# A change to a kernel

A Trainium2 kernel in raw Bass. Each change is traced through the code before it is run; then its result is given, and at the end why.

## The inputs

From the reference program:

~~~python
kernel_name = 'mk_gnn_resnorm_d4_gnn_r8_18ac4e'
~~~

The reference program's inputs, by name, type and shape:

~~~text
x: float32 [6250, 96]
src: int32 [206250]
dst: int32 [206250]
edge_attr_32: float32 [206250, 32]
L0_gnn_qW: float32 [96, 96]
L0_gnn_kW: float32 [96, 96]
L0_gnn_vW: float32 [96, 96]
L1_gnn_We: float32 [32, 96]
L1_gnn_be: float32 [96]
L1_gnn_W1: float32 [96, 96]
L1_gnn_b1: float32 [96]
L1_gnn_W2: float32 [96, 96]
L1_gnn_b2: float32 [96]
L1_gnn_gamma: float32 [96]
L1_gnn_beta: float32 [96]
L2_gnn_W1_msg: float32 [96, 96]
L2_gnn_W1_edge: float32 [32, 96]
L2_gnn_W1_root: float32 [96, 96]
L2_gnn_b1: float32 [96]
L2_gnn_W2_msg: float32 [96, 96]
L2_gnn_W2_edge: float32 [32, 96]
L2_gnn_W2_root: float32 [96, 96]
L2_gnn_b2: float32 [96]
L3_gnn_W: float32 [96, 96]
L3_gnn_att_src: float32 [96]
L3_gnn_att_dst: float32 [96]
L3_gnn_bias: float32 [96]
~~~

## The kernel

This version passes the check below. Parts that the changes do not touch are left out, as marked.

~~~python
from contextlib import ExitStack
import numpy as np
import concourse.bass as bass
from concourse import mybir
F32 = mybir.dt.float32
BF16 = mybir.dt.bfloat16
I32 = mybir.dt.int32
U16 = mybir.dt.uint16
ALU = mybir.AluOpType
ACT = mybir.ActivationFunctionType
AX_X = mybir.AxisListType.X
P = 128
K = 4
U = 4
CH = P * K
G = 7
# ... lines 17 to 25 left out
def loop(eng, n, body, last_apart=False, apart=1):
    for i in range(n):
        body(i)
class Steps:
    def __init__(self, sem, names):
        self.sem, self.names = sem, list(names)
    def give(self, instruction, name):
        assert name in self.names
        instruction.then_inc(self.sem, 1)
    def wait(self, eng, name, it, back=0):
        n, at = len(self.names), self.names.index(name) + 1
        wait_count(eng, self.sem, it, n, at - back * n)
def wait_count(eng, sem, it, per, plus):
    if isinstance(it, int):
        if it * per + plus > 0:
            eng.wait_ge(sem, it * per + plus)
    else:
        assert FIRST_PASS[0] * per + plus > 0
        eng.wait_ge(sem, it * per + plus)
        if id(eng) in PASSED:
            eng.sem_inc(PASSED[id(eng)], 1)
# ... lines 47 to 52 left out
def build(nc, t, n_nodes, n_edges, D, DE):
    NT, NCH = padded_sizes(n_nodes, n_edges)
    NG = NT // G
    NROW = NT * P
    EP = NCH * CH
    EC = EP // P
# ... lines 59 to 76 left out
    HW = D + 2
    DN = D + 1
    NTL = NCH * K
    RG = 6
    assert NTL <= 4 * 512
    assert TROW % P == 0 and D % HEADS == 0 and NT <= P and CH == 512
    def scratch(name, shape, dt=F32):
        return nc.dram_tensor(name, shape, dt, kind="Internal").ap()
# ... lines 85 to 89 left out
    scan_out0 = scratch("scan_out0", (EP0, PAY))
    x_tab = scratch("x_tab", (NROW, D))
    h_tab = scratch("h_tab", (NROW, HW))
    keep_row = scratch("keep_row", (EP,), BF16)
# ... lines 94 to 100 stand in the diff
        return ap1d.rearrange("(a n) -> a n", a=1).to_broadcast([parts, n])
    with ExitStack() as top:
        for eng, name in ((nc.sync, "passed_sp"), (nc.gpsimd, "passed_pool")):
            PASSED[id(eng)] = top.enter_context(nc.semaphore(name))
        row_got = [top.enter_context(nc.semaphore(f"row_got{g}")) for g in range(G)]
        out_stored = top.enter_context(nc.semaphore("out_stored"))
        edge_got = [top.enter_context(nc.semaphore(f"edge_got{i}")) for i in range(RG)]
        edge_got_before = [0] * RG
        node_got = [top.enter_context(nc.semaphore(f"node_got{i}")) for i in range(2)]
        node_got_before = [0, 0]
        starts_put = top.enter_context(nc.semaphore("starts_put"))
        def keepb(name, shape, dt=F32):
            return top.enter_context(nc.sbuf_tensor(name, shape, dt))
        X = keepb("X", [P, NT, D])
        R = keepb("R", [P, NT, D])
        ident = keepb("ident", [P, P])
        ones_f = keepb("ones_f", [1, P])
        eps_col = keepb("eps_col", [P, 1])
# ... lines 119 to 122 left out
        sum_idx = keepb("sum_idx", [P, NT], I32)
# ... lines 124 to 127 left out
        src_tcols = keepb("src_tcols", [P, NTL + U * K], I32)
# ... lines 129 to 131 left out
        end0_idx = keepb("end0_idx", [P, NT], I32)
        asrc = keepb("asrc", [P, NT])
        adst = keepb("adst", [P, NT])
        w96 = {n: keepb("w_" + n, [D, D]) for n in
# ... lines 136 to 142 stand in the diff
                self.name, self.group, self.used = name, group, []
            def __enter__(self):
                self.ctx = ExitStack()
                self.ctx.__enter__()
# ... lines 147 to 151 left out
            def sb(self, n, shape, dt=F32):
                return self.ctx.enter_context(nc.sbuf_tensor(f"{self.name}_{n}", shape, dt))
            def ps(self, n, shape):
                return self.ctx.enter_context(nc.psum_tensor(f"{self.name}_{n}", shape, F32))
            def sem(self, n):
                if self.group and not n.startswith("g"):
                    key = f"{self.group}_{n}"
                    if key not in group_sems:
                        group_sems[key] = top.enter_context(nc.semaphore(key))
# ... lines 161 to 163 left out
            def steps(self, n, names):
                return Steps(self.sem(n), names)
            def block(self):
                return self.ctx.enter_context(nc.Block())
        def dve_layernorm(e, V, it, y, d, sq, s1, s2, out, y_step, act, out_free=lambda: None):
# ... lines 169 to 182 left out
            V.give(e.tensor_tensor(out, d, s1[:, :].unsqueeze(2).to_broadcast([P, G, D]), ALU.mult), "ln_out")
            V.wait(e, "ln_out", it)
        LN = ["ln_sum", "ln_mean", "ln_cent", "ln_sq", "ln_var", "ln_rstd", "ln_out"]
        def act_std(e, A, V, it, s2):
            V.wait(e, "ln_var", it)
            A.give(e.activation(s2[:, :], s2[:, :], ACT.Sqrt, bias=eps_col[:, 0:1], scale=1.0 / D), "ln_std")
        def pe_transpose_group(e, T, TP, src, it, name):
            for g in range(G):
                ins = e.transpose(TP[0:D, g * P:(g + 1) * P], src[:, g, :], ident[:, :])
            T.give(ins, name)
        with Phase("prep", group="prep") as ph:
# ... lines 194 to 202 left out
            prev = ph.sb("prev", [P, 1])
# ... lines 204 to 217 left out
            before = ph.sb("before", [P, NT])
# ... lines 219 to 221 left out
            xT = ph.sb("xT", [D, G * P])
# ... lines 223 to 225 left out
            TP = ph.ps("TP", [P, SC])
# ... lines 227 to 230 left out
            s_ld, s_x, s_qkv, s_w, s_first = (ph.sem(n) for n in ("ld", "x", "qkv", "w", "first"))
            s_q, s_kv, s_z = ph.sem("q"), ph.sem("kv"), ph.sem("z")
            p_io, p_set, p_ident, p_node, p_mat, p_tail = (ph.sem("p_" + n) for n in ("io", "set", "ident", "node", "mat", "tail"))
            t_tr, t_mm, t_f = ph.sem("t_tr"), ph.sem("t_mm"), ph.sem("t_f")
            a_xT, a_tab, a_ff, a_row, a_le, a_cnt = (ph.sem("a_" + n) for n in ("xT", "tab", "ff", "row", "le", "cnt"))
            s_v, s_prev, s_st = ph.sem("v"), ph.sem("prev"), ph.sem("st")
            s_ready, s_fwd, s_up, s_cross, s_back, s_low = (ph.sem(n) for n in ("ready", "fwd", "up", "cross", "back", "low"))
            s_src, s_rel, s_keep, s_int, s_last, s_turn = (ph.sem(n) for n in ("src", "rel", "keep", "int", "last", "turn"))
# ... lines 239 to 241 left out
            assert NCH <= 512 and G * CH <= NT * D
            loads = [(src_cols[:, 0:NCH * K], t["src_cols"]), (src_tcols[:, 0:NTL], t["src_tcols"])]
            for n, key in (("W1", "L1_gnn_W1"), ("W2", "L1_gnn_W2"), ("W1_msg", "L2_gnn_W1_msg"), ("W1_root", "L2_gnn_W1_root"),
                           ("W2_msg", "L2_gnn_W2_msg"), ("W2_root", "L2_gnn_W2_root"), ("W", "L3_gnn_W")):
# ... lines 246 to 254 stand in the diff
            def pairs(buf, lo, n, y):
                v = buf[:, lo:lo + n].rearrange("p (b h y) -> p b h y", h=2, y=y)
                return v[:, :, 0, :], v[:, :, 1, :]
            with nc.Block() as block:
                @block.sync
                def _(e):
                    e.dma_start(raw[0][:, :], t["sort_src"]).then_inc(s_ld, 16)
# ... lines 262 to 579 left out
            keep_b = ph.sb("keep_b", [P, EC], BF16)
# ... lines 581 to 583 left out
            s_ld, s_first, s_pe, s_le, s_row, s_cnt, s_f = (ph.sem(n) for n in ("ld", "first", "pe", "le", "row", "cnt", "f"))
# ... lines 585 to 599 left out
                def _(e):
                    e.wait_ge(s_first, 1)
                    e.matmul(firsts_ps[:, 0:NCH0], ones_f[:, :], first_f[:, :], start=True, stop=True).then_inc(s_pe, 1)
                @block.gpsimd
                def _(e):
                    for q in range(NT):
                        e.wait_ge(s_row, q // G + 1)
                        if q >= G:
                            e.wait_ge(s_cnt, q - G + 1)
                        e.indirect_dma_start(got_i[:, q % G, :], None, src_rows,
                                             bass.IndirectOffsetOnAxis(row_i[:, q:q + 1], axis=0)).then_inc(s_g[q % G], 16)
# ... lines 611 to 666 left out
            s_init = ph.sem("init")
# ... lines 668 to 680 left out
            def after(e, sem, count):
                if count > 0:
                    e.wait_ge(sem, count)
# ... lines 684 to 702 left out
                def _(e):
                    for c in range(NCH0):
                        u = c % U
                        after(e, v_pay, c - U + 1)
                        for k in range(K):
                            e.indirect_dma_start(got[u][:, k, :], None, kv_tab,
                                                 bass.IndirectOffsetOnAxis(dst_c[:, c * K + k:c * K + k + 1], axis=0)).then_inc(s_g[u], 16)
# ... lines 710 to 812 left out
            sq = ph.sb("sq", [P, G, D])
            s1, s2 = ph.sb("s1", [P, G]), ph.sb("s2", [P, G])
            xo = ph.sb("xo", [P, G, D])
            V = ph.steps("V", ["den", "rden", "res", "x2", "y"] + LN + ["biased"])
            A = ph.steps("A", ["ln_std"])
# ... lines 818 to 821 left out
            v_idx = ph.sem("own")
# ... lines 823 to 825 left out
                def _(e):
                    e.wait_ge(s_z, 1)
                    e.dma_start(adst_lin.rearrange("(p r) d -> p (r d)", p=P), zero[:, :]).then_inc(s_zd, 16)
                    e.wait_ge(s_zd, 16)
                @block.gpsimd
                def _(e):
                    for it in range(NG):
                        V.wait(e, "res", it, 2)
                        for g in range(G):
                            e.indirect_dma_start(agg[it % 2][:, g, :], None, scan_out0,
                                                 bass.IndirectOffsetOnAxis(end0_idx[:, it * G + g:it * G + g + 1], axis=0)).then_inc(s_g[it % 2], 16)
# ... lines 837 to 880 left out
                        V.give(e.tensor_tensor(xo[:, :, :], X[:, bass.ds(it * G, G), :], rows["be"][:, :].unsqueeze(1).to_broadcast([P, G, D]), ALU.add), "biased")
                    loop(e, NG, body)
                @block.scalar
                def _(e):
                    def body(it):
                        act_std(e, A, V, it, s2)
                        V.wait(e, "biased", it)
                        e.dma_start(x_tab[bass.ds(it * (G * P), G * P), :].rearrange("(g p) d -> p g d", p=P), xo[:, :, :]).then_inc(s_o, 16)
                    loop(e, NG, body)
                    e.wait_ge(s_o, 16 * NG)
        for i in range(2):
            node_got_before[i] += 16 * G * len(range(i, NG, 2))
        def after(e, sem, count):
            if count > 0:
                e.wait_ge(sem, count)
# ... lines 896 to 912 left out
                s_init = ph.sem("init")
# ... lines 914 to 917 left out
                t_attr, a_relu = ph.sem("t_attr"), ph.sem("a_msg")
# ... lines 919 to 951 left out
                    def _(e):
                        for c in range(NCH):
                            after(e, v_add, c - RG + 1)
                            for k in range(K):
                                e.indirect_dma_start(got[c % RG][:, k, :], None, x_tab,
                                                     bass.IndirectOffsetOnAxis(src_cols[:, c * K + k:c * K + k + 1], axis=0)).then_inc(edge_got[c % RG], 16)
# ... lines 958 to 1013 left out
                        def _(e):
                            for c in range(NCH):
                                e.wait_ge(v_add, c + 1)
                                e.activation(emsg[c % 3][:, :, :], emsg[c % 3][:, :, :], ACT.Relu).then_inc(a_relu, 1)
# ... lines 1018 to 1042 left out
        def cols_of(it):
            return slice(it * G * P, (it + 1) * G * P)
        def tiles_of(it):
            return slice(it * G, (it + 1) * G)
# ... lines 1047 to 1065 left out
            v_h, v_bn, v_gain = ph.sem("v_h"), ph.sem("v_bn"), ph.sem("v_gain")
            carried, s_carried, v_carry = ph.sb("carried", [P, 3, D]), ph.sem("carried"), ph.sem("v_carry")
            t_tr, t_m1, t_m2 = ph.sem("t_tr"), ph.sem("t_m1"), ph.sem("t_m2")
            a_hT, a_r1, a_h2, a_std = ph.sem("a_hT"), ph.sem("a_r1"), ph.sem("a_h2"), ph.sem("a_std")
            with nc.Block() as block:
                @block.gpsimd
                def _(e):
                    gather_ends(e, agg, scan_out, s_g, v_h)
                @block.sync
                def _(e):
                    e.dma_start(carried[:, :, :], carried_rows.to_broadcast([P, 3, D])).then_inc(s_carried, 16)
# ... lines 1077 to 1148 left out
                sq = p2.sb("sq", [P, G, D])
                s1, s2 = p2.sb("s1", [P, G]), p2.sb("s2", [P, G])
# ... lines 1151 to 1154 left out
                t_turn, t_tr, t_mm = p2.sem("t_tr"), p2.sem("t_mm"), p2.sem("t_f")
# ... lines 1156 to 1216 left out
                        def normal(it):
                            e.wait_ge(a_std, it + 1)
                            e.reciprocal(s2[:, :], s2[:, :]).then_inc(v_x, 1)
                            e.wait_ge(v_x, 2 * it + 1)
                            e.tensor_tensor(X[:, tiles_of(it), :], d[it % 2][:, :, :], s2[:, :].unsqueeze(2).to_broadcast([P, G, D]), ALU.mult).then_inc(v_x, 1)
# ... lines 1222 to 1231 left out
                    def _(e):
                        for it in range(NG):
                            e.wait_ge(a_tab, it + 1)
                            e.dma_start(x_tab[cols_of(it), :].rearrange("(g p) d -> p g d", p=P), tab[it % 2][:, :, :]).then_inc(s_st[it % 2], 16)
                        for i in range(2):
                            e.wait_ge(s_st[i], 16 * len(range(i, NG, 2)))
# ... lines 1238 to 1240 left out
        with Phase("n4", group="node") as ph:
            agg, both, conv, tab = ([ph.sb(f"{n}{i}", [P, G, D]) for i in range(2)] for n in ("agg", "both", "conv", "tab"))
# ... lines 1243 to 1245 left out
            s_st = [ph.sem(n) for n in ("a_r1", "a_h2")]
            v_sum, v_conv = ph.sem("v_h"), ph.sem("v_bn")
            carried, s_carried, v_carry = ph.sb("carried", [P, 3, D]), ph.sem("carried"), ph.sem("v_carry")
            t_tr, t_mm, a_xT, a_tab = ph.sem("t_tr"), ph.sem("t_m1"), ph.sem("a_hT"), ph.sem("a_std")
            with nc.Block() as block:
                @block.gpsimd
                def _(e):
                    gather_ends(e, agg, scan_out, s_g, v_sum)
# ... lines 1254 to 1292 left out
                def _(e):
                    e.dma_start(carried[:, :, :], carried_rows.to_broadcast([P, 3, D])).then_inc(s_carried, 16)
                    for it in range(NG):
                        e.wait_ge(a_tab, it + 1)
                        e.dma_start(x_tab[cols_of(it), :].rearrange("(g p) d -> p g d", p=P), tab[it % 2][:, :, :]).then_inc(s_st[it % 2], 16)
                    for i in range(2):
                        e.wait_ge(s_st[i], 16 * len(range(i, NG, 2)))
        for i in range(2):
            node_got_before[i] += 16 * G * len(range(i, NG, 2))
# ... lines 1302 to 1458 stand in the diff
            z = ph.sb("z", [BT, P])
            zl = ph.sb("zl", [BT, P])
            own = ph.sb("own", [BT, P])
# ... lines 1462 to 1473 left out
            M = [ph.ps(f"M{s}", [P, CH]) for s in range(2)]
            Z = [ph.ps(f"Z{s}", [P, CH]) for s in range(2)]
            B = [ph.ps(f"B{s}", [P, CH]) for s in range(2)]
# ... lines 1477 to 1483 stand in the diff
            A = [ph.steps(f"A{u}", ["msg", "out"]) for u in range(U)]
            V = [ph.steps(f"V{u}", ["top", "add", "scan"]) for u in range(U)]
            H = ph.steps("H", [f"hold{u}" for u in range(U)] + ["exp"])
# ... lines 1487 to 1494 left out
            def lagging(u, lag):
                v, back = behind(u, lag)
                return v, back + 1
# ... lines 1498 to 1503 stand in the diff
                        e.dma_start(out_c[bass.ds(it * U + (u - 1 - U), 1)].rearrange("a p x -> (a p) x"),
                                    out[v][:, :, :].rearrange("p k d -> p (k d)")).then_inc(s_st[v], 16)
                    def body(it):
                        VB.wait(e, "d", it, 1)
                        e.dma_start(ad_t[:, :], ad_b[bass.ds(it, 1)].rearrange("a t e -> (a t) e")).then_inc(s_row, 16)
                        e.dma_start(neg_t[:, :], neg_b[bass.ds(it, 1)].rearrange("a t e -> (a t) e")).then_inc(s_row, 16)
# ... lines 1510 to 1513 left out
                    for u in range(U):
                        store(NI, u)
                    store(NI + 1, 0)
                    for u in range(U):
# ... lines 1518 to 1529 stand in the diff
                        v, back = lagging(u, 1)
                        V[v].wait(e, "scan", it, back)
                        w, back2 = lagging(u, 3)
                        A[w].wait(e, "out", it, back2)
# ... lines 1534 to 1536 left out
                    def step(it, u):
                        s = u % 2
                        v, back = lagging(u, 2)
# ... lines 1540 to 1551 left out
                    def batch(it):
# ... lines 1553 to 1563 left out
                        H.wait(e, "exp", it)
                        e.sem_inc(s_passed, 1)
                        TB.give(e.transpose(WT[:, 0:BT], wd[:, 0, :], ident[0:BT, 0:BT]), "weights")
                    def body(it):
                        if not isinstance(it, int) or it > 0:
# ... lines 1569 to 1575 stand in the diff
                    turn_back(NI + 1, 0)
                @block.vector
                def _(e):
                    e.memset(run[1][:, :], 0.0).then_inc(s_init, 1)
# ... lines 1580 to 1591 stand in the diff
                        x, back3 = lagging(u, 3)
                        A[v].wait(e, "msg", it, back)
                        T[v].wait(e, "fwd", it, back)
                        V[w].wait(e, "scan", it, back2)
                        T[x].wait(e, "back", it, back3)
                        p, q = v % 2, w % 2
                        V[v].give(e.tensor_tensor_scan(run[p][:, :], Z[p][0:HW, :], msg[p][:, :], run[q][:, CH - 1:CH], ALU.mult, ALU.add), "scan")
                    def step(it, u):
                        v, back = lagging(u, 2)
                        if u == 0:
                            TB.wait(e, "weights", it, 1)
                        T[v].wait(e, "fwd", it, back)
                        V[u].give(e.tensor_copy(emsg[u % 2][:, :, DN], WT[:, BT + u * K:BT + (u + 1) * K]), "top")
                        V[u].give(e.tensor_tensor(emsg[u % 2][:, :, 0:DN], hold[:, u * K:(u + 1) * K, 0:DN],
# ... lines 1606 to 1614 stand in the diff
                            VB.wait(e, name, it)
                        wait_count(e, s_row, it, 32, 32)
                        TB.wait(e, "scores", it)
                        op(e.tensor_tensor(z[:, :], ST, ad_t[:, :], ALU.add), "z")
                        op(e.scalar_tensor_tensor(zl[:, :], z[:, :], 0.2, z[:, :], ALU.mult, ALU.max), "leaky")
                        VB.give(e.tensor_tensor_scan(own[:, :], neg_t[:, :], zl[:, :], NEG, ALU.add, ALU.max), "own")
# ... lines 1621 to 1628 left out
                        VB.give(e.tensor_tensor(z[:, :], rm[:, 0:P], neg_t[:, :], ALU.add), "before")
# ... lines 1630 to 1632 left out
                        H.wait(e, "exp", it)
# ... lines 1634 to 1636 left out
                        VB.give(e.tensor_copy(parts[32:32 + BT, :], mid[:, :]), "mid32")
                        VB.give(e.tensor_tensor(parts[64:64 + BT, :], z[:, :], mid[:, :], ALU.subtract), "low")
                    def body(it):
# ... lines 1640 to 1646 stand in the diff
                        step(NI, u)
                    scan(NI + 1, 0)
                @block.scalar
                def _(e):
                    def to_out(it, u):
                        v, back = lagging(u, 1)
# ... lines 1653 to 1655 left out
                    def step(it, u):
                        v, back = lagging(u, 2)
                        T[u].wait(e, "fwd", it, 1)
                        V[v].wait(e, "scan", it, back)
                        A[u].give(e.activation(msg[u % 2][:, :], M[u % 2][0:HW, :], ACT.Copy), "msg")
                        if summed(it, u, 1):
                            to_out(it, u)
                    def body(it):
# ... lines 1664 to 1672 stand in the diff
                    for u in range(U):
                        step(NI, u)
                    to_out(NI + 1, 0)
        with Phase("n7", group="node") as ph:
            agg = [ph.sb(f"agg{i}", [P, G, HW]) for i in range(2)]
# ... lines 1678 to 1681 left out
            own = [ph.sb(f"own{i}", [P, G, D]) for i in range(2)]
# ... lines 1683 to 1685 left out
            sq = [ph.sb(f"sq{i}", [P, G, D]) for i in range(2)]
            s1, s2 = ph.sb("s1", [P, G]), ph.sb("s2", [P, G])
            s_g, got_before, s_o = node_got, list(node_got_before), out_stored
            s_own = ph.sem("own")
            F = ph.steps("V", ["edge_max", "or_none", "top", "edge_z", "own_z"])
            W = ph.steps("H", ["den_edges", "den", "one_over", "share"])
            S = ph.steps("T", ["edges", "sum", "biased"])
            L = ph.steps("AH", ["x", "mean_sum", "mean", "centre"])
            O = ph.steps("O", ["var", "rstd", "out"])
# ... lines 1695 to 1698 left out
                def _(e):
                    for it in range(NG):
                        S.wait(e, "edges", it, 2)
                        for g in range(G):
                            e.indirect_dma_start(agg[it % 2][:, g, :], None, scan_out3,
                                                 bass.IndirectOffsetOnAxis(end_idx[:, it * G + g:it * G + g + 1], axis=0)).then_inc(s_g[it % 2], 16)
# ... lines 1705 to 1737 left out
                        S.give(e.tensor_tensor(y[i][:, :, :], y[i][:, :, :], own[i][:, :, :], ALU.add), "sum")
                        S.wait(e, "sum", it)
                        S.give(e.tensor_tensor(y[i][:, :, :], y[i][:, :, :], rows["bias"][:, :].unsqueeze(1).to_broadcast([P, G, D]), ALU.add), "biased")
# ... lines 1741 to 1750 left out
                        L.give(e.tensor_tensor(d[i][:, :, :], th[i][:, :, :], bc(s1[:, :], D), ALU.subtract), "centre")
                    def variance(it):
                        AS.wait(e, "square", it)
                        O.give(e.tensor_reduce(s2[:, :], sq[it % 2][:, :, :], AX_X, ALU.add), "var")
                    def normal(it):
                        i = it % 2
                        AS.wait(e, "std", it)
                        O.give(e.reciprocal(s2[:, :], s2[:, :]), "rstd")
                        O.wait(e, "rstd", it)
                        O.give(e.tensor_tensor(X[:, it * G:(it + 1) * G, :], d[i][:, :, :], bc(s2[:, :], D), ALU.mult), "out")
# ... lines 1761 to 1788 left out
                    def square(it):
                        L.wait(e, "centre", it)
                        O.wait(e, "var", it, 2)
                        AS.give(e.activation(sq[it % 2][:, :, :], d[it % 2][:, :, :], ACT.Square), "square")
                        O.wait(e, "var", it)
                        AS.give(e.activation(s2[:, :], s2[:, :], ACT.Sqrt, bias=eps_col[:, 0:1], scale=1.0 / D), "std")
# ... lines 1795 to 1821 left out
    n_nodes, D = x.shape
    n_edges, DE = attr.shape
    NT, NCH = padded_sizes(n_nodes, n_edges)
# ... lines 1825 to 1837 left out
        rows = np.full(P * 2048, n_nodes, a.dtype)
# ... lines 1839 to 1855 left out
~~~

## The check

Each version is built for the chip and then run in the instruction-level simulator with its race detector on. The run must end, and the outputs must be finite and agree with the reference within bounds. A version can fail by a data race, a semaphore race, a deadlock, NaN or inf, wrong values, a read of memory that it has not written, or a refusal by the build. The simulator fills memory that was never written with NaN and refuses most reads of bytes that still belong to an earlier tile.

## Change 1, to the kernel above

~~~diff
--- before.py
+++ after.py
@@ -94,7 +94,6 @@
     neg_row = scratch("neg_row", (EP,), BF16)
     ad_row = scratch("ad_row", (EP,))
     adst_lin = scratch("adst_lin", (EP, 1))
-    carry_dram = scratch("carry_dram", (3, P))
     scan_out = scratch("scan_out", (EP + 3 * CHS + 1, D))
     scan_out3 = scratch("scan_out3", (EP + 1, HW))
     def bcast_row(ap1d, parts, n):
@@ -136,7 +135,8 @@
                ("qW", "kW", "vW", "W1", "W2", "W1_msg", "W1_root", "W2_msg", "W2_root", "W")}
         we = {n: keepb("we_" + n, [P, K * D]) for n in ("We", "W1_edge", "W2_edge")}
         cols = {n: keepb("c_" + n, [D, 1]) for n in ("b1", "b2", "gamma", "beta")}
-        rows = {n: keepb("r_" + n, [P, D]) for n in ("be", "l2b1", "l2b2", "att_src", "att_dst", "bias")}
+        rows = {n: keepb("r_" + n, [P, D]) for n in ("be", "l2b1", "l2b2", "bias")}
+        att = keepb("att", [D, 2])
         group_sems = {}
         class Phase:
             def __init__(self, name, group=None):
@@ -246,9 +246,10 @@
                 loads.append((w96[n][:, :], t[key]))
             for n, key in (("b1", "L1_gnn_b1"), ("b2", "L1_gnn_b2"), ("gamma", "L1_gnn_gamma"), ("beta", "L1_gnn_beta")):
                 loads.append((cols[n][:, :], t[key].rearrange("(n a) -> n a", a=1)))
-            for n, key in (("be", "L1_gnn_be"), ("l2b1", "L2_gnn_b1"), ("l2b2", "L2_gnn_b2"), ("att_src", "L3_gnn_att_src"),
-                           ("att_dst", "L3_gnn_att_dst"), ("bias", "L3_gnn_bias")):
+            for n, key in (("be", "L1_gnn_be"), ("l2b1", "L2_gnn_b1"), ("l2b2", "L2_gnn_b2"), ("bias", "L3_gnn_bias")):
                 loads.append((rows[n][:, :], bcast_row(t[key], P, D)))
+            for n, key in enumerate(("L3_gnn_att_src", "L3_gnn_att_dst")):
+                loads.append((att[:, n:n + 1], t[key].rearrange("(n a) -> n a", a=1)))
             for n, key in (("We", "L1_gnn_We"), ("W1_edge", "L2_gnn_W1_edge"), ("W2_edge", "L2_gnn_W2_edge")):
                 for k in range(K):
                     loads.append((we[n][k * DE:(k + 1) * DE, k * D:(k + 1) * D], t[key]))
@@ -1302,157 +1303,150 @@
         edge_pass("e2b", False, neg_row, ALU.add, ALU.max, we["W2_edge"], root=(w96["W2_root"], rows["l2b2"]))
         node_cols.close()
         with Phase("n6", group="node") as ph:
-            agg, both, conv, d, sq, x_new = (ph.sb(n, [P, G, D]) for n in ("agg", "both", "conv", "d", "sq", "x_new"))
+            agg, d, tab = ([ph.sb(f"{n}{i}", [P, G, w]) for i in range(2)] for n, w in (("agg", D), ("d", D), ("tab", HW)))
+            both, conv, sq = (ph.sb(n, [P, G, D]) for n in ("both", "conv", "sq"))
             s1, s2 = ph.sb("s1", [P, G]), ph.sb("s2", [P, G])
-            xT = ph.sb("xT", [D, G * P])
-            tab = ph.sb("tab", [P, G, HW])
-            pr_src, pr_dst = ph.sb("pr_src", [P, G, D]), ph.sb("pr_dst", [P, G, D])
-            starts = ph.sb("starts", [P, G], I32)
-            ad = ph.sb("ad", [P, G])
-            TP = ph.ps("TP", [P, 1024])
-            O = ph.ps("O", [P, 1024])
-            V = ph.steps("V", ["sum", "leaky", "y"] + LN + ["keep"])
-            H = ph.steps("H", ["starts", "times_src", "times_dst", "asrc", "adst", "keep_asrc", "keep_adst"])
-            T = ph.steps("T", ["tr", "mm"])
-            A = ph.steps("A", ["ln_std"])
-            AH = ph.steps("AH", ["xT", "h", "keep_h"])
-            s_g, got_before, s_one, s_o, s_sc = node_got[0], node_got_before[0], ph.sem("one"), ph.sem("o"), starts_put
+            xT = [ph.sb(f"xT{i}", [D, G * P]) for i in range(2)]
+            WT, w_ext = ph.sb("WT", [D, D]), ph.sb("w_ext", [D, HW])
+            TP = [ph.ps(f"TP{i}", [P, 1024]) for i in range(2)]
+            O = [ph.ps(f"O{i}", [P, 1024]) for i in range(2)]
             carried, s_carried, v_carry = ph.sb("carried", [P, 3, D]), ph.sem("carried"), ph.sem("v_carry")
+            s_g, got_before, s_one, s_sc = node_got, list(node_got_before), ph.sem("one"), starts_put
+            s_st = [ph.sem(n) for n in ("o", "own")]
+            v_sum, v_y, v_mean, v_d, v_var, v_x = (ph.sem(n) for n in ("v_h", "V", "v_gain", "v_bn", "H", "T"))
+            t_w, t_tr, t_mm = ph.sem("t_m2"), ph.sem("t_tr"), ph.sem("t_m1")
+            a_w, a_sq, a_std, a_xT, a_ad, a_tab = (ph.sem(n) for n in ("AH", "a_hT", "a_std", "a_r1", "A", "a_h2"))
+            LAG = 3
+            by_tile = lambda o: o[:, 0:G * P].rearrange("p (g c) -> p g c", c=P)
             with nc.Block() as block:
+                @block.gpsimd
+                def _(e):
+                    def ends(it):
+                        after(e, v_sum, it - 1)
+                        for g in range(G):
+                            q = it * G + g
+                            e.indirect_dma_start(agg[it % 2][:, g, :], None, scan_out, bass.IndirectOffsetOnAxis(sum_idx[:, q:q + 1], axis=0)).then_inc(s_g[it % 2], 16)
+                    def starts(it):
+                        e.wait_ge(a_ad, it + 1)
+                        for g in range(G):
+                            q = it * G + g
+                            e.indirect_dma_start(adst_lin, bass.IndirectOffsetOnAxis(start_idx[:, q:q + 1], axis=0), adst[:, q:q + 1],
+                                                 None, bounds_check=EP - 1, oob_is_err=False).then_inc(s_sc, 16)
+                    for it in range(NG + LAG):
+                        if it < NG:
+                            ends(it)
+                        if it >= LAG:
+                            starts(it - LAG)
                 @block.vector
                 def _(e):
-                    def scores(it, back):
-                        at = bass.ds((it - back) * G, G)
-                        wait_count(e, s_sc, it, 16 * G, -16 * G * back)
-                        H.give(e.tensor_scalar(starts[:, :], start_idx[:, at], 1.0, None, ALU.mult), "starts")
-                        AH.wait(e, "h", it, back)
-                        H.give(e.tensor_tensor(pr_src[:, :, :], tab[:, :, 0:D], rows["att_src"][:, :].unsqueeze(1).to_broadcast([P, G, D]), ALU.mult), "times_src")
-                        H.give(e.tensor_tensor(pr_dst[:, :, :], tab[:, :, 0:D], rows["att_dst"][:, :].unsqueeze(1).to_broadcast([P, G, D]), ALU.mult), "times_dst")
-                        H.wait(e, "times_src", it, back)
-                        H.give(e.tensor_reduce(tab[:, :, D + 1], pr_src[:, :, :], AX_X, ALU.add), "asrc")
-                        H.wait(e, "times_dst", it, back)
-                        H.give(e.tensor_reduce(ad[:, :], pr_dst[:, :, :], AX_X, ALU.add), "adst")
-                        H.wait(e, "adst", it, back)
-                        H.give(e.tensor_scalar(asrc[:, at], tab[:, :, D + 1], 1.0, None, ALU.mult), "keep_asrc")
-                        H.give(e.tensor_scalar(adst[:, at], ad[:, :], 1.0, None, ALU.mult), "keep_adst")
-                    def body(it):
-                        wait_count(e, s_g, it, 16 * G, 16 * G + got_before)
+                    def head(it):
+                        i = it % 2
+                        e.wait_ge(s_g[i], got_before[i] + 16 * G * (it // 2 + 1))
                         if it == 0:
                             e.wait_ge(s_carried, 16)
-                        raise_carried(e, agg, carried, it, v_carry)
-                        V.give(e.tensor_tensor(both[:, :, :], agg[:, :, :], R[:, tiles_of(it), :], ALU.add), "sum")
-                        V.wait(e, "sum", it)
-                        V.give(e.scalar_tensor_tensor(conv[:, :, :], both[:, :, :], 0.01, both[:, :, :], ALU.mult, ALU.max), "leaky")
-                        V.wait(e, "leaky", it)
-                        V.give(e.tensor_tensor(conv[:, :, :], conv[:, :, :], X[:, bass.ds(it * G, G), :], ALU.add), "y")
-                        dve_layernorm(e, V, it, conv[:, :, :], d[:, :, :], sq[:, :, :], s1, s2, x_new[:, :, :], "y", A,
-                                      out_free=lambda: T.wait(e, "tr", it, 1))
-                        V.give(e.tensor_scalar(X[:, bass.ds(it * G, G), :], x_new[:, :, :], 1.0, None, ALU.mult), "keep")
-                        if not isinstance(it, int) or it > 0:
-                            scores(it, 1)
-                    e.memset(tab[:, :, D:D + 1], 1.0).then_inc(s_one, 1)
-                    loop(e, NG, body, apart=2)
-                    scores(NG, 1)
+                        raise_carried(e, agg[i], carried, it, v_carry)
+                        e.tensor_tensor(both[:, :, :], agg[i][:, :, :], R[:, tiles_of(it), :], ALU.add).then_inc(v_sum, 1)
+                        e.wait_ge(v_sum, it + 1)
+                        e.scalar_tensor_tensor(conv[:, :, :], both[:, :, :], 0.01, both[:, :, :], ALU.mult, ALU.max).then_inc(v_y, 1)
+                        e.wait_ge(v_y, 2 * it + 1)
+                        e.tensor_tensor(conv[:, :, :], conv[:, :, :], X[:, tiles_of(it), :], ALU.add).then_inc(v_y, 1)
+                    def centre(it):
+                        e.wait_ge(v_y, 2 * it + 2)
+                        e.tensor_reduce(s1[:, :], conv[:, :, :], AX_X, ALU.add).then_inc(v_mean, 1)
+                        e.wait_ge(v_mean, 2 * it + 1)
+                        e.tensor_scalar(s1[:, :], s1[:, :], 1.0 / D, None, ALU.mult).then_inc(v_mean, 1)
+                        e.wait_ge(v_mean, 2 * it + 2)
+                        e.tensor_tensor(d[it % 2][:, :, :], conv[:, :, :], s1[:, :].unsqueeze(2).to_broadcast([P, G, D]), ALU.subtract).then_inc(v_d, 1)
+                    def variance(it):
+                        e.wait_ge(a_sq, it + 1)
+                        after(e, v_x, 2 * it)
+                        e.tensor_reduce(s2[:, :], sq[:, :, :], AX_X, ALU.add).then_inc(v_var, 1)
+                    def normal(it):
+                        e.wait_ge(a_std, it + 1)
+                        e.reciprocal(s2[:, :], s2[:, :]).then_inc(v_x, 1)
+                        e.wait_ge(v_x, 2 * it + 1)
+                        e.tensor_tensor(X[:, tiles_of(it), :], d[it % 2][:, :, :], s2[:, :].unsqueeze(2).to_broadcast([P, G, D]), ALU.mult).then_inc(v_x, 1)
+                    for i in range(2):
+                        e.memset(tab[i][:, :, D:D + 1], 1.0).then_inc(s_one, 1)
+                    head(0)
+                    centre(0)
+                    for it in range(NG):
+                        if it + 1 < NG:
+                            head(it + 1)
+                        variance(it)
+                        if it + 1 < NG:
+                            centre(it + 1)
+                        normal(it)
                 @block.tensor
                 def _(e):
-                    def body(it):
-                        V.wait(e, "ln_out", it)
-                        AH.wait(e, "xT", it, 1)
-                        pe_transpose_group(e, T, TP, x_new, it, "tr")
-                        AH.wait(e, "xT", it)
-                        AH.wait(e, "keep_h", it, 1)
+                    e.transpose(TP[0][0:D, 0:D], w96["W"][:, :], ident[0:D, 0:D]).then_inc(t_w, 1)
+                    e.wait_ge(a_w, 1)
+                    e.matmul(O[0][0:D, 0:2], WT[:, :], att[:, :], start=True, stop=True).then_inc(t_w, 1)
+                    for it in range(NG):
+                        i = it % 2
+                        e.wait_ge(v_x, 2 * it + 2)
+                        after(e, a_xT, it - 1)
                         for g in range(G):
-                            ins = e.matmul(O[:, g * P:g * P + D], xT[:, g * P:(g + 1) * P], w96["W"][:, :], start=True, stop=True)
-                        T.give(ins, "mm")
-                    loop(e, NG, body)
+                            ins = e.transpose(TP[i][0:D, g * P:(g + 1) * P], X[:, it * G + g, :], ident[:, :])
+                        ins.then_inc(t_tr, 1)
+                        e.wait_ge(a_xT, it + 1)
+                        e.wait_ge(a_w, 3)
+                        after(e, a_tab, it - 1)
+                        for g in range(G):
+                            ins = e.matmul(O[i][:, g * P:g * P + HW], xT[i][:, g * P:(g + 1) * P], w_ext[:, :], start=True, stop=True)
+                        ins.then_inc(t_mm, 1)
                 @block.scalar
                 def _(e):
-                    def body(it):
-                        act_std(e, A, V, it, s2)
-                        T.wait(e, "tr", it)
-                        AH.give(e.activation(xT[:, :], TP[0:D, 0:G * P], ACT.Copy), "xT")
-                        T.wait(e, "mm", it)
-                        wait_count(e, s_o, it, 16, 0)
-                        h = O[:, 0:G * P].rearrange("p (g c) -> p g c", c=P)[:, :, 0:D]
-                        H.wait(e, "keep_asrc", it, 1)
-                        AH.give(e.activation(tab[:, :, 0:D], h, ACT.Copy), "h")
-                        AH.give(e.activation(R[:, bass.ds(it * G, G), :], h, ACT.Copy), "keep_h")
-                    loop(e, NG, body)
+                    def square(it):
+                        e.wait_ge(v_d, it + 1)
+                        after(e, v_var, it)
+                        e.activation(sq[:, :, :], d[it % 2][:, :, :], ACT.Square).then_inc(a_sq, 1)
+                    def table(it):
+                        i = it % 2
+                        e.wait_ge(t_tr, it + 1)
+                        after(e, t_mm, it - 1)
+                        e.activation(xT[i][:, :], TP[i][0:D, 0:G * P], ACT.Copy).then_inc(a_xT, 1)
+                        e.wait_ge(t_mm, it + 1)
+                        o = by_tile(O[i])
+                        e.activation(adst[:, tiles_of(it)], o[:, :, D + 1], ACT.Copy).then_inc(a_ad, 1)
+                        if it > 1:
+                            e.wait_ge(s_st[i], 16 * (it // 2))
+                        else:
+                            e.wait_ge(s_one, 2)
+                        e.activation(tab[i][:, :, 0:D], o[:, :, 0:D], ACT.Copy)
+                        e.activation(tab[i][:, :, D + 1], o[:, :, D], ACT.Copy)
+                        e.activation(asrc[:, tiles_of(it)], o[:, :, D], ACT.Copy)
+                        e.activation(R[:, tiles_of(it), :], o[:, :, 0:D], ACT.Copy).then_inc(a_tab, 1)
+                    e.wait_ge(t_w, 1)
+                    e.activation(WT[:, :], TP[0][0:D, 0:D], ACT.Copy).then_inc(a_w, 1)
+                    e.activation(w_ext[:, 0:D], w96["W"][:, :], ACT.Copy).then_inc(a_w, 1)
+                    e.wait_ge(t_w, 2)
+                    e.activation(w_ext[:, D:HW], O[0][0:D, 0:2], ACT.Copy).then_inc(a_w, 1)
+                    square(0)
+                    for it in range(NG):
+                        e.wait_ge(v_var, it + 1)
+                        e.activation(s2[:, :], s2[:, :], ACT.Sqrt, bias=eps_col[:, 0:1], scale=1.0 / D).then_inc(a_std, 1)
+                        if it + 1 < NG:
+                            square(it + 1)
+                        table(it)
                 @block.sync
                 def _(e):
-                    def body(it):
-                        H.wait(e, "asrc", it)
-                        e.dma_start(h_tab[bass.ds(it * (G * P), G * P), :].rearrange("(g p) d -> p g d", p=P), tab[:, :, :]).then_inc(s_o, 16)
                     e.dma_start(carried[:, :, :], carried_rows.to_broadcast([P, 3, D])).then_inc(s_carried, 16)
-                    e.wait_ge(s_one, 1)
-                    loop(e, NG, body)
-                    e.wait_ge(s_o, 16 * NG)
-                @block.gpsimd
-                def _(e):
-                    def scatter(it, back):
-                        H.wait(e, "adst", it, back)
-                        for g in range(G):
-                            e.indirect_dma_start(adst_lin, bass.IndirectOffsetOnAxis(starts[:, g:g + 1], axis=0), ad[:, g:g + 1],
-                                                 None, bounds_check=EP - 1, oob_is_err=False).then_inc(s_sc, 16)
-                    def body(it):
-                        V.wait(e, "sum", it, 1)
-                        for g in range(G):
-                            e.indirect_dma_start(agg[:, g, :], None, scan_out, bass.IndirectOffsetOnAxis(sum_idx[:, it * G + g:it * G + g + 1], axis=0)).then_inc(s_g, 16)
-                        if not isinstance(it, int) or it > 1:
-                            scatter(it, 2)
-                    loop(e, NG, body, apart=2)
-                    scatter(NG, 2)
-                    scatter(NG, 1)
-                    e.wait_ge(s_sc, 16 * G * NG)
-        node_got_before[0] += 16 * G * NG
-        with Phase("d3", group="prep") as ph:
+                    for it in range(NG):
+                        e.wait_ge(a_tab, it + 1)
+                        e.dma_start(h_tab[cols_of(it), :].rearrange("(g p) d -> p g d", p=P), tab[it % 2][:, :, :]).then_inc(s_st[it % 2], 16)
+                    for i in range(2):
+                        e.wait_ge(s_st[i], 16 * len(range(i, NG, 2)))
+        with Phase("e3", group="edge") as ph:
+            NI, BT = NCH // U, U * K
+            s_passed = ph.sem("passed")
             first = ph.sb("first", [P, EC])
             keep_b = ph.sb("keep_b", [P, EC], BF16)
             ad_e = ph.sb("ad_e", [P, EC])
             still = ph.sb("still", [P, EC])
             zeros = ph.sb("zeros", [P, EC])
-            row = ph.sb("row", [1, 3, P])
-            prev = ph.sb("prev", [P, 1])
-            s_ld, s_z, s_v, s_c, s_o = ph.sem("ld"), ph.sem("z"), ph.sem("v"), ph.sem("c"), ph.sem("o")
-            pm = lambda ap: ap.rearrange("(p c) -> p c", p=P)
-            col = lambda ap: ap.rearrange("(p a) -> p a", a=1)
-            with nc.Block() as block:
-                @block.vector
-                def _(e):
-                    e.memset(zeros[:, :], 0.0).then_inc(s_z, 1)
-                    e.memset(row[:, 2, :], 0.0).then_inc(s_z, 1)
-                    e.wait_ge(s_z, 2)
-                    e.wait_ge(s_ld, 32)
-                    e.tensor_tensor_scan(still[:, :], keep_b[:, :], zeros[:, :], 1.0, ALU.mult, ALU.add).then_inc(s_v, 1)
-                    e.tensor_tensor_scan(ad_e[:, :], keep_b[:, :], first[:, :], 0.0, ALU.mult, ALU.add).then_inc(s_v, 1)
-                    e.wait_ge(s_c, 64)
-                    e.tensor_tensor_scan(row[:, 2, 1:P], row[:, 1, 0:P - 1], row[:, 0, 0:P - 1], 0.0, ALU.mult, ALU.add).then_inc(s_v, 1)
-                    e.wait_ge(s_c, 96)
-                    e.wait_ge(s_v, 2)
-                    e.scalar_tensor_tensor(ad_e[:, :], still[:, :], prev[:, 0:1], ad_e[:, :], ALU.mult, ALU.add).then_inc(s_v, 1)
-                @block.sync
-                def _(e):
-                    e.dma_start(first[:, :], adst_lin.rearrange("(p c) d -> p (c d)", p=P)).then_inc(s_ld, 16)
-                    e.dma_start(keep_b[:, :], pm(keep_row)).then_inc(s_ld, 16)
-                    e.wait_ge(s_v, 2)
-                    e.dma_start(col(carry_dram[0, :]), ad_e[:, EC - 1:EC]).then_inc(s_c, 16)
-                    e.dma_start(col(carry_dram[1, :]), still[:, EC - 1:EC]).then_inc(s_c, 16)
-                    e.wait_ge(s_c, 32)
-                    e.dma_start(row[:, 0, :], carry_dram[0:1, :]).then_inc(s_c, 16)
-                    e.dma_start(row[:, 1, :], carry_dram[1:2, :]).then_inc(s_c, 16)
-                    e.wait_ge(s_v, 3)
-                    e.wait_ge(s_c, 64)
-                    e.dma_start(carry_dram[2:3, :], row[:, 2, :]).then_inc(s_c, 16)
-                    e.wait_ge(s_c, 80)
-                    e.dma_start(prev[:, :], col(carry_dram[2, :])).then_inc(s_c, 16)
-                    e.wait_ge(s_v, 4)
-                    e.dma_start(pm(ad_row), ad_e[:, :]).then_inc(s_o, 16)
-                    e.wait_ge(s_o, 16)
-        with Phase("e3", group="edge") as ph:
-            NI, BT = NCH // U, U * K
-            s_passed = ph.sem("passed")
-            idx = [ph.sb(f"idx{u}", [P, K], I32) for u in range(U)]
-            got = [ph.sb(f"got{u}", [P, K, HW]) for u in range(U)]
+            row = ph.sb("row", [1, P])
+            got = [ph.sb(f"got{u}", [P, K, HW]) for u in range(RG)]
             hold = ph.sb("hold", [P, BT, HW])
             ad_t = ph.sb("ad_t", [BT, P])
             neg_t = ph.sb("neg_t", [BT, P], BF16)
@@ -1477,7 +1471,8 @@
             small = ph.ps("small", [P, 512])
             ST, CT, PV = small[0:BT, 0:P], small[0:1, P:P + 2 * BT], small[0:BT, 2 * P:2 * P + 1]
             WT = ph.ps("WT", [P, 512])
-            s_ix, s_init, s_row = ph.sem("ix"), ph.sem("init"), ph.sem("row")
+            s_init, s_row = ph.sem("init"), ph.sem("row")
+            s_keep, s_first, s_spread, v_spread, t_carry = (ph.sem(n) for n in ("mask0", "mask1", "mask2", "v_scan", "t_attr"))
             s_g, got_before = edge_got, list(edge_got_before)
             s_st = [ph.sem(f"st{u}") for u in range(U)]
             T = [ph.steps(f"T{u}", ["fwd", "back"]) for u in range(U)]
@@ -1498,6 +1493,13 @@
             with nc.Block() as block:
                 @block.sync
                 def _(e):
+                    pm = lambda ap: ap.rearrange("(p c) -> p c", p=P)
+                    e.dma_start(keep_b[:, :], pm(keep_row)).then_inc(s_keep, 16)
+                    e.wait_ge(starts_put, 16 * G * NG)
+                    e.dma_start(first[:, :], adst_lin.rearrange("(p c) d -> p (c d)", p=P)).then_inc(s_first, 16)
+                    e.wait_ge(v_spread, 5)
+                    e.dma_start(pm(ad_row), ad_e[:, :]).then_inc(s_spread, 16)
+                    e.wait_ge(s_spread, 16)
                     def store(it, u):
                         v, back = lagging(u, 1)
                         A[v].wait(e, "out", it, back)
@@ -1518,12 +1520,12 @@
                         e.wait_ge(s_st[u], 16 * NI)
                 @block.gpsimd
                 def _(e):
-                    def step(it, u):
-                        wait_count(e, s_ix, it, U, u + 1)
-                        H.wait(e, f"hold{u}", it, 1)
+                    for c in range(NCH):
+                        if c >= RG:
+                            H.wait(e, f"hold{(c - RG) % U}", (c - RG) // U)
                         for k in range(K):
-                            e.indirect_dma_start(got[u][:, k, :], None, h_tab, bass.IndirectOffsetOnAxis(idx[u][:, k:k + 1], axis=0)).then_inc(s_g[u], 16)
-                    loop(e, NI, lambda it: [step(it, u) for u in range(U)])
+                            q = c * K + k
+                            e.indirect_dma_start(got[c % RG][:, k, :], None, h_tab, bass.IndirectOffsetOnAxis(src_tcols[:, q:q + 1], axis=0)).then_inc(s_g[c % RG], 16)
                 @block.tensor
                 def _(e):
                     def turn_back(it, u):
@@ -1569,7 +1571,13 @@
                             for u in range(U):
                                 step(it, u)
                         batch(it)
-                    e.wait_ge(s_init, 7)
+                    e.wait_ge(v_spread, 2)
+                    e.transpose(small[0:1, 0:P], still[:, EC - 1:EC], ident[:, :])
+                    e.transpose(small[0:1, P:2 * P], ad_e[:, EC - 1:EC], ident[:, :]).then_inc(t_carry, 1)
+                    e.wait_ge(v_spread, 4)
+                    e.transpose(WT[:, 0:1], row[:, :], ident[0:1, 0:1]).then_inc(t_carry, 1)
+                    e.wait_ge(v_spread, 5)
+                    e.wait_ge(s_init, 9)
                     loop(e, NI, body, apart=4)
                     for u in range(U):
                         step(NI, u)
@@ -1580,12 +1588,23 @@
                     e.memset(carry[:, :], 0.0).then_inc(s_init, 1)
                     e.memset(sel[:, :, :], 0.0).then_inc(s_init, 1)
                     e.memset(parts[:, :], 0.0).then_inc(s_init, 1)
-                    for u in range(U):
-                        e.tensor_scalar(idx[u][:, :], src_tcols[:, u * K:(u + 1) * K], 1.0, None, ALU.mult).then_inc(s_ix, 1)
-                    e.wait_ge(s_init, 4)
+                    e.memset(zeros[:, :], 0.0).then_inc(s_init, 1)
+                    e.memset(row[:, :], 0.0).then_inc(s_init, 1)
+                    e.wait_ge(s_init, 6)
                     for at in (0, 32, 64):
                         e.tensor_copy(sel[at:at + BT, :, 0:DN], ident[at:at + BT, at:at + BT].unsqueeze(2).to_broadcast([BT, BT, DN])).then_inc(s_init, 1)
-                    e.wait_ge(s_init, 7)
+                    e.wait_ge(s_keep, 16)
+                    e.tensor_tensor_scan(still[:, :], keep_b[:, :], zeros[:, :], 1.0, ALU.mult, ALU.add).then_inc(v_spread, 1)
+                    e.wait_ge(s_first, 16)
+                    e.tensor_tensor_scan(ad_e[:, :], keep_b[:, :], first[:, :], 0.0, ALU.mult, ALU.add).then_inc(v_spread, 1)
+                    e.wait_ge(t_carry, 1)
+                    e.tensor_copy(row[:, 1:P], small[0:1, P:2 * P - 1]).then_inc(v_spread, 1)
+                    e.wait_ge(v_spread, 3)
+                    e.tensor_tensor_scan(row[:, 1:P], small[0:1, 0:P - 1], row[:, 1:P], 0.0, ALU.mult, ALU.add).then_inc(v_spread, 1)
+                    e.wait_ge(t_carry, 2)
+                    e.scalar_tensor_tensor(ad_e[:, :], still[:, :], WT[:, 0:1], ad_e[:, :], ALU.mult, ALU.add).then_inc(v_spread, 1)
+                    e.wait_ge(v_spread, 5)
+                    e.wait_ge(s_init, 9)
                     def scan(it, u):
                         v, back = lagging(u, 1)
                         w, back2 = lagging(u, 2)
@@ -1606,9 +1625,6 @@
                                                   WT[:, u * K:(u + 1) * K].unsqueeze(2).to_broadcast([P, K, DN]), ALU.mult), "add")
                         if summed(it, u, 1):
                             scan(it, u)
-                    def refill(it, u):
-                        wait_count(e, s_g[u], it, 16 * K, 16 * K + got_before[u])
-                        e.tensor_scalar(idx[u][:, :], src_tcols[:, bass.ds((it * U + U + u) * K, K)], 1.0, None, ALU.mult).then_inc(s_ix, 1)
                     def batch(it):
                         def op(ins, name):
                             VB.give(ins, name)
@@ -1640,7 +1656,6 @@
                         for u in range(U):
                             if not isinstance(it, int) or it > 0:
                                 step(it, u)
-                            refill(it, u)
                         batch(it)
                     loop(e, NI, body, apart=4)
                     for u in range(U):
@@ -1664,9 +1679,10 @@
                         for u in range(U):
                             if not isinstance(it, int) or it > 0:
                                 step(it, u)
-                            wait_count(e, s_g[u], it, 16 * K, 16 * K + got_before[u])
+                            c = it * U + u
+                            e.wait_ge(s_g[c % RG], got_before[c % RG] + 16 * K * (c // RG + 1))
                             V[u].wait(e, "add", it, 1)
-                            H.give(e.activation(hold[:, u * K:(u + 1) * K, :], got[u][:, :, :], ACT.Copy), f"hold{u}")
+                            H.give(e.activation(hold[:, u * K:(u + 1) * K, :], got[c % RG][:, :, :], ACT.Copy), f"hold{u}")
                         VB.wait(e, "d", it)
                         H.give(e.activation(wd[:, :, :], wd[:, :, :], ACT.Exp), "exp")
                     loop(e, NI, body, apart=4)
~~~

### Trace

1. Hunks in order.
   - `carry_dram` goes.
   - `rows` loses `att_src` and `att_dst`; a top-level `att` [D, 2] enters, loaded by two column DMAs in `loads`.
   - n6 is rewritten: `agg`, `d`, `tab`, `xT`, `TP` and `O` are doubled, `WT` and `w_ext` are new. It gathers on `node_got[0]` and `node_got[1]`, and scatters on `starts_put`.
   - The line `node_got_before[0] += 16 * G * NG` and phase d3 are deleted.
   - e3 gains the spread (`first`, `keep_b`, `still`, `ad_e`, `zeros`, `row`), a six-deep `got` and direct `src_tcols` indices. `idx`, `s_ix` and `refill` go. `s_init` now counts to 9.

2. n6 set-up. PE transposes W into `TP[0]`; scalar copies it to `WT` (`a_w` 1). The matmul with lhsT `WT` gives W·att in `O[0][0:D, 0:2]`, and scalar copies that into `w_ext[:, D:HW]` (`a_w` 3). The main matmul waits `a_w` 3, so `O[0]` is not overwritten before it is read. Column D of the product is the source score and D+1 the destination score. `tab` takes column D at D+1 and `adst` takes D+1, so the roles match.

3. PSUM in n6. Four tiles of 1024 fp32 are two banks each, eight in all, which is the whole of PSUM. With g = 3 the output occupies 384..384+HW-1; HW would have to exceed 128 to cross a bank, and `TP[0:D, ...]` keeps D within 128 partitions with P as stride. Can PE write `O[i]` while scalar reads it? Trip 2 waits `a_tab` >= 1, given by the last scalar copy of trip 0. `TP[0]` at trip 2 waits `a_xT` >= 1. Both close.

4. n6 vector and scalar order. Trip 0: `head(0)`, `centre(0)` (`v_d` 1), `head(1)`, then `variance(0)` on `a_sq` 1, `centre(1)` (`v_d` 2), `normal(0)` on `a_std` 1. Scalar: `square(0)`, sqrt on `v_var` 1, `square(1)` on `v_d` 2, `table(0)` on `t_tr` 1. `v_d` 2 precedes `normal(0)`, so no cycle forms. On the last trip the guarded parts fall away and `normal(NG-1)` still releases PE. `s2` is refilled only after `v_x` 2*it, and `sq` only after `v_var` it.

5. n6 gathers. `ends(it)` waits `v_sum` >= it-1, so sum it-2 is done before `agg[it % 2]` is refilled. Trip 0 puts 16*G on `node_got[0]`, trip 1 on `node_got[1]`, trip 2 raises `node_got[0]` to 32*G above its base. `head` waits exactly `got_before[i] + 16 * G * (it // 2 + 1)`. Inside n6 the count is right. `starts(0)` comes after `ends(3)` and waits `a_ad` 1, which needs the gathers of trips 0 and 1 only.

6. Removed scatter wait. n6 no longer ends with `e.wait_ge(s_sc, 16 * G * NG)`. e3's sync queue waits `starts_put` at 16*G*NG before loading `first`. The Trainium skill's DMA page makes the full completion count the proof that data has landed, and that count is taken here. `adst` is top-level, so its bytes outlive n6. The declaration of `start_idx` is left out, so its dtype cannot be confirmed from the printed lines.

7. e3 spread. `v_spread`: `still` 1, `ad_e` 2, row copy 3, row scan 4, combination 5. PE transposes after 2; vector copies after `t_carry` 1; PE turns `row` after 4. The scan takes one tensor from PSUM (`small[0:1, 0:P-1]`) and one from SBUF (`row`), within the PSUM page's limit of one PSUM tensor input. Element 1 becomes the carry of partition 0, and element 0 stays 0 from the memset covered by `s_init` 6. `WT[:, 0:1]` is consumed before `v_spread` 5, for which PE waits before the loop.

8. e3 gathers. For c = 6 the wait is on `hold2` of trip 0, the reader of chunk 2, but slot 0 held chunk 0. Is that too early? (6 - 6) % 4 = 0, so the name is `hold0` of trip 0; the first reading was wrong and the slot is free. For c = 11, chunk 5 gives `hold1` of trip 1, the reader of slot 5. Scalar waits `got_before[c % RG] + 16*K*(c // RG + 1)`; chunk 6 needs the second increment on slot 0. The final `s_init` is six memsets plus three copies, 9, as awaited.

9. Deleted bookkeeping. The printed convention is that `node_got` is created at top level and every user phase that has a later user is followed by an addition to `node_got_before`, as after n4: `node_got_before[i] += 16 * G * len(range(i, NG, 2))`. The old n6 was followed by `node_got_before[0] += 16 * G * NG`. That line is gone; the new text goes from n6's sync block straight to `with Phase("e3", ...)`, and e3 runs straight into n7. Is the addition made elsewhere? n7's unprinted lines are unchanged, and they served a version that had already added n6's share, so they cannot hold it.

10. Consequence in n7. It takes `s_g, got_before, s_o = node_got, list(node_got_before), out_stored`, the base from after n4. Call that b for slot 0. n6 left `node_got[0]` at b + 16*G*ceil(NG/2). n7's first gather batch should be awaited at b + 16*G, a value already reached. For slot 1, n6 left b1 + 16*G*floor(NG/2), and n7's highest wait is that same number. Every such wait in n7 passes at once, first trip to last. The consumer's wait itself is left out, but `got_before` exists only to form it.

11. What follows. Pool issues indirect DMAs into `agg[0]` and `agg[1]`; vector reads those tiles for `edge_max` with nothing ordering the read after the writes. The DMA page puts fixed completion at about 2 µs, so vector is likely there first. The stale increments were themselves finished inside n6 (`head` waited on them), so the damage is an unordered read and write of `agg`, rather than two increments competing for one wait.

12. Ranking. n6 and e3 trace clean on the printed lines. The missing base is certain on every schedule. Its first expected sign is a race between n7's gathers into `agg` and the vector reads; stale or unwritten bytes in `agg` would be the second way to meet it. The forecast is a data race.

Verdict before the run: it fails with a data race (chance of passing: 5 in 100).

### Result

The version read memory that it had not written, or went out of bounds.

~~~text
RuntimeError: Attempt to read data for sbuf tensor n7_agg0 (id: 307) accessed memory that's potentially conflicting with
  - e3_first (line 153, 
~~~

## Trying a fix

Step 9 names the fault: n6's addition to `node_got_before` is missing. The message's `n7_agg0` (id 307) is read before its gather lands; its bytes still belong to `e3_first`, and line 153 is the allocation in `Phase.sb`. Both slots need their share, since n6 now gathers on both.

~~~diff
--- before.py
+++ after.py
@@ -1438,4 +1438,6 @@
                     for i in range(2):
                         e.wait_ge(s_st[i], 16 * len(range(i, NG, 2)))
+        for i in range(2):
+            node_got_before[i] += 16 * G * len(range(i, NG, 2))
         with Phase("e3", group="edge") as ph:
             NI, BT = NCH // U, U * K
~~~

Each n7 wait on `node_got` now starts from what n6 left: 16*G for every trip of that parity, as after n4. The waits can be met, because n7 issues G gathers a trip on the same slot. No space or instruction is added. What remains is a fault in n7 or a race report that the early stop hid; n6 and e3 had already run as far as n7's read, so this risk looks small. Chance of passing: 90 in 100.

The patched version passed the check.

The run confirms that the missing share of `node_got_before` was the fault and that no other fault hid behind it on this check; the patched version was not run on a chip. The patch cures the fault: n7's gather waits start from the counts n6 leaves, so they again hold until n7's own gathers land. It gives up no overlap that the change meant to gain and no part of the change. No other printed place needs the same repair. The line of n7 that waits on `node_got` is left out, so its form is inferred from `got_before` and from n6; the pass with only the base restored bears it out.

## Why change 1 failed

The rule is one of counting. A semaphore that outlives a phase and is not cleared needs a base that includes every increment of the earlier phases, or a wait for at least a count can pass on old increments. The convention is printed after n4, and before the change `node_got_before[0] += 16 * G * NG` kept it for n6 and so protected n7.

A chip would be harmed too (not run): by the Trainium skill's DMA page only the full completion count means the data has landed, so the reader could take old bytes as gathered rows.

The trace in hindsight. Steps 9 and 10 found the cause, and their counts hold on recounting. The wrong turn was in steps 11 and 12, which ranked a data race first and put "stale or unwritten bytes in `agg`" second. That ranking takes it that the race detector speaks before the memory check.

`agg` is a fresh n7 tile: `agg = [ph.sb(f"agg{i}", [P, G, HW]) for i in range(2)]`. Step 11 itself had vector likely there first. A first read that comes ahead of n7's gather meets bytes that the gather has not yet written, and the check's own text says that most reads of an earlier tile's bytes are refused. That pointed to the memory check as the first report.

Step 11 also states as fact that vector's `edge_max` does the read; its line is left out, so this is only likely. Step 12's finding that n6 and e3 trace clean agrees with the run of the patched version, which passed with the base restored and nothing else altered.

To carry over. When a phase sharing a long-lived semaphore is rewritten, check that the Python base counter is raised by exactly that phase's increments on each slot before the next user copies it. If a wait then passes early on a freshly allocated tile that lies on an earlier tile's bytes, and the read comes ahead of the gather that is to write them, a refused read of those bytes is the likely first report.
